# A change to a kernel

A Trainium2 kernel in Tile. Each change is traced through the code before it is run; then its result is given, and at the end why.

## The inputs

From the reference program:

~~~python
kernel_name = 'mk_sandwich_d2_jaxref_r8_be8f3e'
~~~

The reference program's inputs, by name, type and shape:

~~~text
L0_attn_x: float32 [4, 1024, 128]
L0_attn_Wqkv: float32 [384, 128]
L0_attn_Wout: float32 [128, 128]
L0_ffn_w_ln1: float32 [128]
L0_ffn_Wq: float32 [128, 1024]
L0_ffn_Wkva: float32 [128, 48]
L0_ffn_Wkvb: float32 [16, 512]
L0_ffn_Wo: float32 [1024, 128]
L0_ffn_w_ln2: float32 [128]
L0_ffn_Wgate: float32 [128, 8]
L0_ffn_expert_bias: float32 [8]
L0_ffn_Wg: float32 [8, 128, 64]
L0_ffn_Wu: float32 [8, 128, 64]
L0_ffn_Wd: float32 [8, 64, 128]
L0_ffn_sWg: float32 [1, 128, 64]
L0_ffn_sWu: float32 [1, 128, 64]
L0_ffn_sWd: float32 [1, 64, 128]
L1_attn_w_qkv: float32 [128, 384]
L1_ffn_U1: float32 [128, 32]
L1_ffn_V1: float32 [32, 512]
L1_ffn_b1: float32 [512]
L1_ffn_U2: float32 [512, 32]
L1_ffn_V2: float32 [32, 128]
L1_ffn_b2: float32 [128]
~~~

## The kernel

This version passes the check below. Parts that the changes do not touch are left out, as marked.

~~~python
import math
from collections import deque
from contextlib import ExitStack
import concourse.bass as bass
import concourse.tile as tile
from concourse import mybir
from concourse._compat import with_exitstack
from concourse.masks import make_identity
F32 = mybir.dt.float32
AF = mybir.ActivationFunctionType
ALU = mybir.AluOpType
AX = mybir.AxisListType
PSUM = bass.MemoryType.PSUM
P = 128
B, T, D = 4, 1024, 128
NT = T // P
H = 16
NG = 4
DK = 8
EPS = 1e-5
E, I = 8, 64
R = 16
NEG = -1e30
LEAST = -3e38
class Task:
    def __init__(self, gen):
        self.gen = gen
        self.done = False
    def piece(self):
        if not self.done and next(self.gen, self.gen) is self.gen:
            self.done = True
        return not self.done
    def finish(self):
        while self.piece():
            pass
@with_exitstack
def sandwich(ctx: ExitStack, tc: tile.TileContext, a: dict, out: bass.AP):
    nc = tc.nc
    ET = mybir.EngineType
    ctx.enter_context(tc.manual_schedule(engines={ET.PE, ET.Activation, ET.DVE, ET.Pool}))
    const = ctx.enter_context(tc.tile_pool(name="const", bufs=1))
    pool1 = ctx.enter_context(tc.tile_pool(name="pool1", bufs=1))
    pool2 = ctx.enter_context(tc.tile_pool(name="pool2", bufs=2))
    pool3 = ctx.enter_context(tc.tile_pool(name="pool3", bufs=3))
    pool4 = ctx.enter_context(tc.tile_pool(name="pool4", bufs=4))
    ps_s = ctx.enter_context(tc.tile_pool(name="ps_s", bufs=3, space=PSUM))
    ps_av = ctx.enter_context(tc.tile_pool(name="ps_av", bufs=1, space=PSUM))
    ps_m = ctx.enter_context(tc.tile_pool(name="ps_m", bufs=1, space=PSUM))
    def ctile(shape, name):
        return const.tile(shape, F32, tag=name, name=name)
    def load(shape, src, name):
        t = ctile(shape, name)
        nc.sync.dma_start(out=t, in_=src)
        return t
    def mtile(name):
        return ps_m.tile([P, 512], F32, tag="m", name=name)
    xs = []
    for b in range(B):
        xb = ctile([P, NT, D], f"x{b}")
# ... lines 60 to 62 left out
    wqkv_n = pool2.tile([P, 4, D], F32, tag="ta", name="wqkv_n")
# ... lines 64 to 68 left out
    stage = pool1.tile([P, 5 * 512], F32, tag="h", name="stage")
# ... lines 70 to 94 left out
    b1 = load([P, 4], a["L1_ffn_b1"].rearrange("(f p) -> p f", p=P), "b1")
    u2 = load([P, 4, 32], a["L1_ffn_U2"].rearrange("(f p) r -> p f r", p=P), "u2")
# ... lines 97 to 138 left out
    def prepare_weights():
# ... lines 140 to 164 left out
        blocks = pool1.tile([P, NG, 4, R], F32, tag="attT", name="blocks")
# ... lines 166 to 173 left out
        wqn_T = pool1.tile([P, NG, P], F32, tag="att", name="wqn_T")
        wqn = pool2.tile([P, NG, P], F32, tag="ta", name="wqn")
# ... lines 176 to 208 left out
        for s, w in ((0, w3q), (1, w3k)):
            nc.gpsimd.memset(w, 0.0)
            nc.gpsimd.tensor_copy(
                w[:, :, :, 0:DK], w3_n[:, s * D : (s + 1) * D].rearrange("p (g j d) -> p g j d", g=NG, j=4)
            )
        nc.gpsimd.tensor_copy(w3v, w3_n[:, 2 * D : 3 * D])
        nc.vector.tensor_scalar(swd, swd, 0.5, None, ALU.mult)
        yield
    def stats(src):
        mv = pool2.tile([P, NT, 2], F32, tag="mv", name="mv")
        for i in range(NT):
            st = pool3.tile([P, 6], F32, tag="st", name="st")
            nc.vector.bn_stats(st, src[:, i, :])
            nc.vector.bn_aggr(mv[:, i, :], st)
        return mv
    def inv_root(v):
        rs = pool3.tile([P, NT], F32, tag="rs", name="rs")
        nc.vector.tensor_scalar(rs, v, EPS, None, ALU.add)
        nc.gpsimd.tensor_tensor(rs, rs, minus_half, ALU.pow)
        return rs
    def spread(t):
        return t.unsqueeze(2).to_broadcast([P, NT, D])
    def normed(src, dst):
        mv = stats(src)
        rs = inv_root(mv[:, :, 1])
        nc.gpsimd.tensor_tensor(dst, src, spread(mv[:, :, 0]), ALU.subtract)
        nc.gpsimd.tensor_tensor(dst, dst, spread(rs), ALU.mult)
        return mv, rs
    def add_normed(b, y):
        t = pool2.tile([P, NT, D], F32, tag="xn", name="ynorm")
        normed(y, t)
        nc.gpsimd.tensor_tensor(xs[b], xs[b], t, ALU.add)
    def transposed(dst, src, c, weight=None, at=None):
        ps = mtile("ps_t")
        for i in range(4):
            nc.tensor.transpose(ps[:, i * P : (i + 1) * P], src[:, 4 * c + i, :], ident)
        at = 512 * c if at is None else at
        cols = slice(at, at + 512)
        if weight is None:
            nc.scalar.copy(dst[:, cols], ps)
        else:
            nc.scalar.activation(dst[:, cols], ps, AF.Copy, scale=weight)
    def new_xT(name, tag="xT"):
        return pool2.tile([P, T], F32, tag=tag, name=name)
    def normed_transposed(b, xT):
        xn = pool2.tile([P, NT, D], F32, tag="xn", name="xn")
        normed(xs[b], xn)
        yield
        for c in range(2):
            transposed(xT, xn, c)
            yield
    def project8(dst, w, g, xT, c, evacuate):
        cols = slice(512 * c, 512 * c + 512)
        ps = mtile("ps_p")
        nc.tensor.matmul(ps, lhsT=w[:, g].rearrange("p j r -> p (j r)"), rhs=xT[:, cols], start=True, stop=True)
        evacuate(dst[:, cols], ps)
    def values8(xT, w, g, evacuate):
        v = pool3.tile([P, NT, 4, 32], F32, tag="v", name="v")
        nc.gpsimd.memset(v[:, :, :, DK : DK + 1], 1.0)
        nc.gpsimd.memset(v[:, :, :, DK + 1 : 32], 0.0)
        ps = mtile("ps_v")
        for kt in range(NT):
            nc.tensor.matmul(
                ps[:, kt * 32 : (kt + 1) * 32], lhsT=xT[:, kt * P : (kt + 1) * P], rhs=w[:, 32 * g : 32 * g + 32],
                start=True, stop=True,
            )
        evacuate(v[:, :, :, 0:DK], ps[:, 0 : NT * 32].rearrange("p (t j d) -> p t j d", t=NT, j=4))
        return v
    def out_projection(attT, w, c, evacuate):
        ps = mtile("ps_o")
        n = w.shape[1]
        for i in range(4):
            tok = slice(i * P, (i + 1) * P)
            for g in range(n):
                nc.tensor.matmul(
                    ps[:, i * P : (i + 1) * P], lhsT=attT[:, g, tok], rhs=w[:, g, :], start=g == 0, stop=g == n - 1
                )
        evacuate(c, ps.rearrange("p (i e) -> p i e", i=4))
    def to_tokens(num, dst, width):
        ps = mtile("ps_a")
        for i in range(4):
            nc.tensor.transpose(ps[:, i * P : (i + 1) * P], num[:, i * P : (i + 1) * P], ident)
        ps4 = ps.rearrange("p (i j r) -> p i j r", i=4, j=4)
        rec = pool2.tile([P, 4, 4], F32, tag="rec3", name="rec3")
        nc.vector.reciprocal(rec, ps4[:, :, :, width])
        nc.vector.tensor_tensor(
            dst.rearrange("p i (j d) -> p i j d", j=4), ps4[:, :, :, 0:width],
            rec.unsqueeze(3).to_broadcast([P, 4, 4, width]), ALU.mult,
        )
    class First:
        width, has_max, scale = DK, False, 1.0
        def __init__(self, b):
            self.b = b
        def prepare(self, g):
            if g == 0:
                self.att = pool2.tile([P, NT, D], F32, tag="y", name="att1")
                self.xT = new_xT("xT1")
                self.unit = {}
                yield from normed_transposed(self.b, self.xT)
            if g % 2 == 0:
                self.qT = pool3.tile([P, 2, T], F32, tag="qT", name="qT")
                self.kT = pool2.tile([P, 2, T], F32, tag="kT", name="kT")
            qT, kT = self.qT[:, g % 2], self.kT[:, g % 2]
            scale = 1.0 / float(math.sqrt(DK))
            for c in range(2):
                project8(qT, w1q, g, self.xT, c, lambda o, i: nc.vector.tensor_scalar(o, i, scale, None, ALU.mult))
                yield
                project8(kT, w1k, g, self.xT, c, lambda o, i: nc.vector.tensor_copy(o, i))
                yield
            v = values8(self.xT, w1v, g, lambda o, i: nc.vector.tensor_copy(o, i))
            self.unit[g] = qT, kT, v
            yield
        def key_rows(self, g, pp, jj):
            qT, kT, v = self.unit[g]
            r = slice(32 * (2 * pp + jj), 32 * (2 * pp + jj) + 32)
            return qT[r], kT[r]
        def values(self, g, kt, j):
            return self.unit[g][2][:, kt, j, :]
        def clip(self, o):
            nc.vector.tensor_scalar(o, o, float(math.exp(10.0)), float(math.exp(-10.0)), ALU.min, ALU.max)
        def result(self, g, h):
            return self.att[:, 4 * h : 4 * h + 4, 32 * g : 32 * g + 32]
        def tail(self):
            b = self.b
            y = pool1.tile([P, NT, D], F32, tag="y1", name="y1")
            for c in range(2):
                attT = pool1.tile([P, 1, 512], F32, tag="attT", name="att1T")
                transposed(attT[:, 0], self.att, c, at=0)
                yield
                out_projection(attT, w1o, c, lambda c, ps: nc.vector.tensor_copy(y[:, 4 * c : 4 * c + 4, :], ps))
                yield
            add_normed(b, y)
            yield
    def roped(dst, w, w_sw, xT):
        for c in range(2):
            cols = slice(512 * c, 512 * c + 512)
            pa = mtile("pa")
            nc.tensor.matmul(pa, lhsT=w, rhs=xT[:, cols], start=True, stop=True)
            ta = pool2.tile([P, 512], F32, tag="ta", name="ta")
            nc.vector.tensor_tensor(ta, pa, cos[:, cols], ALU.mult)
            yield
            pb = mtile("pb")
            nc.tensor.matmul(pb, lhsT=w_sw, rhs=xT[:, cols], start=True, stop=True)
            tb = pool2.tile([P, 512], F32, tag="tb", name="tb")
            nc.vector.tensor_tensor(tb, pb, sin[:, cols], ALU.mult)
            nc.gpsimd.tensor_tensor(dst[:, cols], ta, tb, ALU.add)
            yield
    class Second:
        width, has_max, scale = R, True, 0.125
        def __init__(self, b):
            self.b = b
        def prepare(self, g):
            b = self.b
            if g == 0:
                self.unit = {}
                self.x0 = pool2.tile([P, NT, D], F32, tag="y", name="x0")
                mv, rs = normed(xs[b], self.x0)
                ms = pool2.tile([P, NT], F32, tag="ms", name="ms")
                nc.vector.tensor_tensor(ms, rs, rs, ALU.mult)
                nc.vector.tensor_tensor(ms, ms, mv[:, :, 1], ALU.mult)
                r2 = inv_root(ms)
                xr = pool2.tile([P, NT, D], F32, tag="xn", name="xr")
                nc.gpsimd.tensor_tensor(xr, self.x0, spread(r2), ALU.mult)
                yield
                self.xT = new_xT("xT2")
                for c in range(2):
                    transposed(self.xT, xr, c, wln1)
                    yield
                self.kT = pool2.tile([P, 2, T], F32, tag="kT", name="kT2")
                flat = lambda w: w.rearrange("p j r -> p (j r)")
                yield from roped(self.kT[:, 0], flat(wkr), flat(wkr_sw), self.xT)
                for pp in (1, 0):
                    nc.gpsimd.tensor_tensor(
                        self.kT[:, pp], self.kT[:, 0], m_row[:, pp : pp + 1].to_broadcast([P, T]), ALU.add
                    )
                yield
                self.v = pool2.tile([P, NT, 32], F32, tag="v2", name="v2l")
                nc.gpsimd.memset(self.v[:, :, R : R + 1], 1.0)
                nc.gpsimd.memset(self.v[:, :, R + 1 : 32], 0.0)
                ps = mtile("ps_v2")
                for kt in range(NT):
                    nc.tensor.matmul(
                        ps[:, kt * R : (kt + 1) * R], lhsT=self.xT[:, kt * P : (kt + 1) * P], rhs=wkva[:, 0:R],
                        start=True, stop=True,
                    )
                nc.scalar.copy(self.v[:, :, 0:R], ps[:, 0 : NT * R].rearrange("p (t c) -> p t c", t=NT))
                yield
            qT = pool3.tile([P, 2, T], F32, tag="qT", name="qT2")
            for pp in range(2):
                pair = 2 * g + pp
                yield from roped(
                    qT[:, pp], w2q[:, 2 * pair : 2 * pair + 2].rearrange("p h r -> p (h r)"),
                    wq_sw[:, 2 * pair : 2 * pair + 2].rearrange("p h r -> p (h r)"), self.xT,
                )
            self.unit[g] = qT
        def query_rows(self, g, pp, jj):
            r = slice(64 * jj, 64 * jj + 64)
            return self.unit[g][r, pp], self.kT[r, pp]
        key_rows = query_rows
        def values(self, g, kt, j):
            return self.v[:, kt, :]
        def clip(self, o):
            pass
        def negate(self, g, h, mx):
            neg = pool2.tile([P, 4, P], F32, tag="neg", name="neg")
            nc.gpsimd.memset(neg, 0.0)
            for pp in range(2):
                nc.vector.tensor_reduce(neg[:, :, R + pp : P : 64], mx[:, :, pp], AX.X, ALU.max, negate=True)
            yield
            ps = mtile("ps_n")
            for i in range(4):
                nc.tensor.transpose(ps[:, i * P : (i + 1) * P], neg[:, i, :], ident)
            qT = self.unit[g]
            cols = slice(512 * h, 512 * h + 512)
            for pp in range(2):
                nc.vector.tensor_tensor(qT[:, pp, cols], ps, qT[:, pp, cols], ALU.add)
            yield
        def result(self, g, h):
            if g == 0 and h == 0:
                self.att = pool1.tile([P, NT, H * R], F32, tag="att", name="att")
            return self.att[:, 4 * h : 4 * h + 4, 64 * g : 64 * g + 64]
        def tail(self):
            b = self.b
            x2 = self.x0
            def residual(c, ps):
                t = slice(4 * c, 4 * c + 4)
                nc.vector.tensor_tensor(x2[:, t, :], ps, x2[:, t, :], ALU.add)
            for c in range(2):
                attT = pool1.tile([P, 2, 512], F32, tag="attT", name="attT2")
                for s in range(2):
                    transposed(attT[:, s], self.att[:, :, s * P : (s + 1) * P], c, at=0)
                    yield
                out_projection(attT, w2o, c, residual)
                yield
            mv = stats(x2)
            ms = pool2.tile([P, NT], F32, tag="ms", name="ms")
            nc.vector.tensor_tensor(ms, mv[:, :, 0], mv[:, :, 0], ALU.mult)
            nc.vector.tensor_tensor(ms, ms, mv[:, :, 1], ALU.add)
            rs = inv_root(ms)
            xr = pool2.tile([P, NT, D], F32, tag="xn", name="xr2")
            nc.gpsimd.tensor_tensor(xr, x2, spread(rs), ALU.mult)
            yield
            xT = pool1.tile([P, T], F32, tag="xT4", name="xTe")
            for c in range(2):
                transposed(xT, xr, c, wln2)
                yield
            combT = []
            yield from gates(xT, combT)
            for c in range(2):
                cols = slice(512 * c, 512 * c + 512)
                h = pool1.tile([P, 5, 512], F32, tag="h", name="h")
                for pr in range(5):
                    n = P if pr < 4 else I
                    both = lambda w: w[:, 2 * pr : 2 * pr + 2].rearrange("p e i -> p (e i)")
                    pg = mtile("pg")
                    nc.tensor.matmul(
                        pg[0:n], lhsT=both(wg) if pr < 4 else swg, rhs=xT[:, cols], start=True, stop=True
                    )
                    th = pool2.tile([P, 512], F32, tag="ta", name="th")
                    nc.scalar.activation(th[0:n], pg[0:n], AF.Tanh, scale=0.5)
                    sg = pool2.tile([P, 512], F32, tag="tb", name="sg")
# ... lines 470 to 477 left out
                    else:
                        gu = pool2.tile([P, 512], F32, tag="ta", name="gu")
                        nc.vector.tensor_tensor(gu, sg, pu, ALU.mult)
                        yield
                        pc = mtile("pc")
                        nc.tensor.matmul(pc, lhsT=both(e_sel), rhs=combT[c][0:E], start=True, stop=True)
                        nc.vector.tensor_tensor(h[:, pr, :], gu, pc, ALU.mult)
                    yield
                py = mtile("py")
                for i in range(4):
                    tok = slice(i * P, (i + 1) * P)
                    for pr in range(4):
                        nc.tensor.matmul(py[:, tok], lhsT=h[:, pr, tok], rhs=wd[:, pr, :], start=pr == 0, stop=False)
                    nc.tensor.matmul(py[:, tok], lhsT=h[0:I, 4, tok], rhs=swd, start=False, stop=True)
                t = slice(4 * c, 4 * c + 4)
                nc.vector.tensor_tensor(
                    x2[:, t, :], py.rearrange("p (i e) -> p i e", i=4), x2[:, t, :], ALU.add
                )
                yield
            add_normed(b, x2)
            yield
    def gates(xT, combT):
        ps = mtile("ps_g")
        for i in range(NT):
            nc.tensor.matmul(
                ps[:, i * E : (i + 1) * E], lhsT=xT[:, i * P : (i + 1) * P], rhs=wgate, start=True, stop=True
            )
        g8 = lambda name: pool1.tile([P, NT, E], F32, tag=name, name=name)
        g1 = lambda name: pool1.tile([P, NT], F32, tag=name, name=name)
        over = lambda t: t.unsqueeze(2).to_broadcast([P, NT, E])
        lg = g8("lg")
        nc.vector.tensor_tensor(
            lg, ps[:, 0 : NT * E].rearrange("p (t e) -> p t e", t=NT),
            ebias.unsqueeze(1).to_broadcast([P, NT, E]), ALU.add,
        )
        yield
        top = g1("top")
        nc.vector.tensor_reduce(top, lg, AX.X, ALU.max)
        nc.vector.tensor_tensor(lg, lg, over(top), ALU.subtract)
        pe = g8("pe")
        nc.scalar.activation(pe, lg, AF.Exp)
        yield
        tot = g1("tot")
        nc.vector.tensor_reduce(tot, pe, AX.X, ALU.add)
        rtot = g1("rtot")
        nc.vector.reciprocal(rtot, tot)
        pr = g8("pr")
        nc.vector.tensor_tensor(pr, pe, over(rtot), ALU.mult)
        mine = pr.unsqueeze(3).to_broadcast([P, NT, E, E])
        other = pr.unsqueeze(2).to_broadcast([P, NT, E, E])
        gt = pool2.tile([P, NT, E, E], F32, tag="ta", name="gt")
        eq = pool2.tile([P, NT, E, E], F32, tag="tb", name="eq")
        nc.vector.tensor_tensor(gt, other, mine, ALU.is_gt)
        nc.vector.tensor_tensor(eq, other, mine, ALU.is_equal)
        yield
        nc.vector.tensor_tensor(eq, eq, tri.unsqueeze(1).to_broadcast([P, NT, E, E]), ALU.mult)
        nc.vector.tensor_tensor(gt, gt, eq, ALU.add)
        rank = g8("rank")
        nc.vector.tensor_reduce(rank, gt, AX.X, ALU.add)
        yield
        kept = g8("kept")
        nc.vector.tensor_scalar(kept, rank, 1.5, 0.5, ALU.is_lt, ALU.mult)
        nc.vector.tensor_tensor(kept, kept, pr, ALU.mult)
        two = g1("two")
        nc.vector.tensor_reduce(two, kept, AX.X, ALU.add)
        nc.vector.tensor_scalar(two, two, 2.0, None, ALU.mult)
        rtwo = g1("rtwo")
        nc.vector.reciprocal(rtwo, two)
        comb = g8("comb")
        nc.vector.tensor_tensor(comb, kept, over(rtwo), ALU.mult)
        yield
        for c in range(2):
            ps = mtile("ps_ct")
            for i in range(4):
                nc.tensor.transpose(ps[0:E, i * P : (i + 1) * P], comb[:, 4 * c + i, :], ident)
            combT.append(pool2.tile([33, 512], F32, tag="pT", name="combT"))
            nc.scalar.copy(combT[c][0:E], ps[0:E, :])
            yield
    class Third:
        width, has_max, scale = DK, True, float(1.0 / math.sqrt(DK))
        def __init__(self, b):
            self.b = b
        def prepare(self, g):
            if g == 0:
                self.unit = {}
                self.xT = new_xT("xT3")
                yield from normed_transposed(self.b, self.xT)
            if g % 2 == 0:
                self.qT = pool3.tile([P, 2, T], F32, tag="qT", name="qT3")
                self.kT = pool2.tile([P, 2, T], F32, tag="kT", name="kT3")
            qT, kT = self.qT[:, g % 2], self.kT[:, g % 2]
            for c in range(2):
                project8(qT, w3q, g, self.xT, c, lambda o, i: nc.scalar.copy(o, i))
                yield
                project8(
                    kT, w3k, g, self.xT, c, lambda o, i: nc.scalar.activation(o, i, AF.Identity, bias=one_row)
                )
                yield
            v = values8(self.xT, w3v, g, lambda o, i: nc.scalar.copy(o, i))
            self.unit[g] = qT, kT, v
            yield
        def query_rows(self, g, pp, jj):
            qT, kT, v = self.unit[g]
            r = slice(32 * (2 * pp + jj), 32 * (2 * pp + jj) + 32)
            return qT[r], kT[r]
        key_rows = query_rows
        def values(self, g, kt, j):
            return self.unit[g][2][:, kt, j, :]
        def clip(self, o):
            pass
        def negate(self, g, h, mx):
            neg = pool2.tile([P, 4, P], F32, tag="neg", name="neg")
            nc.gpsimd.memset(neg, 0.0)
            nc.vector.tensor_reduce(
                neg[:, :, DK:P:32], mx.rearrange("p t a j c -> p t (a j) c"), AX.X, ALU.max, negate=True
            )
            yield
            ps = mtile("ps_n")
            for i in range(4):
                nc.tensor.transpose(ps[:, i * P : (i + 1) * P], neg[:, i, :], ident)
            qT = self.unit[g][0]
            cols = slice(512 * h, 512 * h + 512)
            nc.vector.tensor_tensor(qT[:, cols], ps, qT[:, cols], ALU.add)
            yield
        def result(self, g, h):
            if g == 0 and h == 0:
                self.y = pool2.tile([P, NT, D], F32, tag="y", name="y3")
            return self.y[:, 4 * h : 4 * h + 4, 32 * g : 32 * g + 32]
        def tail(self):
            b = self.b
            add_normed(b, self.y)
            yield
            xT = pool1.tile([P, T], F32, tag="xT4", name="xT4")
            yield from normed_transposed(b, xT)
            y = pool1.tile([P, NT, D], F32, tag="y1", name="y4")
            for c in range(2):
                cols = slice(512 * c, 512 * c + 512)
                ps = mtile("ps_r")
                nc.tensor.matmul(ps[0:32, :], lhsT=u1, rhs=xT[:, cols], start=True, stop=True)
                pT = pool2.tile([33, 512], F32, tag="pT", name="pT")
                nc.scalar.copy(pT[0:32], ps[0:32, :])
                yield
                h = pool1.tile([P, 5, 512], F32, tag="h", name="h4")
                for f in range(4):
                    ph = mtile("ph")
                    nc.tensor.matmul(ph, lhsT=v1[:, f * P : (f + 1) * P], rhs=pT[0:32], start=True, stop=True)
                    nc.scalar.activation(h[:, f, :], ph, AF.Gelu_apprx_tanh, bias=b1[:, f : f + 1])
                    if f % 2:
                        yield
                pq = mtile("pq")
                for f in range(4):
                    nc.tensor.matmul(pq[0:32, :], lhsT=u2[:, f, :], rhs=h[:, f, :], start=f == 0, stop=f == 3)
                qT = pool2.tile([33, 512], F32, tag="pT", name="qT4")
                nc.gpsimd.memset(qT[32:33, :], 1.0)
                nc.scalar.copy(qT[0:32, :], pq[0:32, :])
                yield
                po = mtile("po")
                for i in range(4):
                    tok = slice(i * P, (i + 1) * P)
                    nc.tensor.matmul(po[:, tok], lhsT=qT[:, tok], rhs=v2, start=True, stop=True)
                nc.scalar.copy(y[:, 4 * c : 4 * c + 4, :], po.rearrange("p (i e) -> p i e", i=4))
                yield
            add_normed(b, y)
            nc.sync.dma_start(out=out[b].rearrange("(n p) d -> p n d", p=P), in_=xs[b])
            yield
    LAG = 2
    LEAD = 22
    EARLY = 30
    layers = [[L(b) for b in range(B)] for L in (First, Second, Third)]
    units = [(layer[b], g) for layer in layers for b in range(B) for g in range(NG)]
    prep = [Task(u.prepare(g)) for u, g in units]
    tails = {}
    urgent, behind = deque(), deque()
    behind.append(Task(prepare_weights()))
    negated = {}
    def need_tail(u):
        while u not in tails or not tails[u].done:
            behind[0].finish()
            behind.popleft()
    def need_prep(n):
        for i in range(n + 1):
            if prep[i].done:
                continue
            u, g = units[i]
            if g == 0 and i // NG > 1:
                need_tail(units[i - 2 * NG][0])
            prep[i].finish()
    def weight_tiles(n):
        u, g = units[n]
        state = {}
        for h in range(2):
            for kt in range(4 * h + 4):
                for pp in range(2):
                    yield n, h, kt, pp, state
    def max_tiles(n):
        mx = {}
        for h in range(2):
            for qt in range(4 * h, 4 * h + 4):
                for c in range(h + 1):
                    for pp in (1, 0):
                        yield n, h, qt, c, pp, mx
    def max_step(n, h, qt, c, pp, mx):
        u, g = units[n]
        need_prep(n)
        if h not in mx:
            mx[h] = pool2.tile([P, 4, 2, 2, h + 1], F32, tag=f"mx{h}", name="mx")
        w = min(512, (qt + 1) * P - 512 * c)
        ps = ps_s.tile([P, 2, 512], F32, tag="s", name="ps_q")
        for jj in range(2):
            q, k = u.query_rows(g, pp, jj)
            nc.tensor.matmul(
                ps[:, jj, 0:w], lhsT=q[:, qt * P : (qt + 1) * P], rhs=k[:, 512 * c : 512 * c + w],
                start=True, stop=True,
            )
        if c == h:
            diag = ps[:, :, w - P : w]
            nc.vector.tensor_tensor(diag, diag, cmask.unsqueeze(1).to_broadcast([P, 2, P]), ALU.add)
        nc.vector.tensor_reduce(mx[h][:, qt - 4 * h, pp, :, c], ps[:, :, 0:w], AX.X, ALU.max)
        if qt == 4 * h + 3 and c == h and pp == 0:
            negated[n, h] = Task(u.negate(g, h, mx[h]))
            urgent.append(negated[n, h])
    def products(n, h, kt, pp, state, pt, q0):
        u, g = units[n]
        last = 4 * h + 3
        if kt == 0 and pp == 0:
            state["acc"] = ps_av.tile([P, 512], F32, tag="av", name="av")
        acc = state["acc"]
        for jj in range(2):
            j = 2 * pp + jj
            nc.tensor.matmul(
                acc[32 * j : 32 * j + 32, q0:512], lhsT=u.values(g, kt, j), rhs=pt[:, jj, q0:512],
                start=kt == 0, stop=kt == last, tile_position=(0, 32 * j),
            )
        if kt == last and pp == 1:
            num = pool2.tile([P, 512], F32, tag="num", name="num")
            nc.scalar.copy(num, acc)
            def back():
                to_tokens(num, u.result(g, h), u.width)
                yield
            urgent.append(Task(back()))
            if g == NG - 1 and h == 1:
                urgent[-1].finish()
                tails[u] = Task(u.tail())
                behind.append(tails[u])
    def weight_step(n, h, kt, pp, state):
        u, g = units[n]
        need_prep(n)
        if u.has_max and not negated[n, h].done:
            negated[n, h].finish()
        q0 = max(0, kt * P - 512 * h)
        ps = ps_s.tile([P, 2, 512], F32, tag="s", name="ps_k")
        for jj in range(2):
            q, k = u.key_rows(g, pp, jj)
            nc.tensor.matmul(
                ps[:, jj, q0:512], lhsT=k[:, kt * P : (kt + 1) * P], rhs=q[:, 512 * h + q0 : 512 * h + 512],
                start=True, stop=True,
            )
        pt = pool4.tile([P, 2, 512], F32, tag="pt", name="pt")
        nc.scalar.activation(pt[:, :, q0:512], ps[:, :, q0:512], AF.Exp, scale=u.scale)
        u.clip(pt[:, :, q0:512])
        if kt >= 4 * h:
            nc.gpsimd.affine_select(
                out=pt[:, :, q0 : q0 + P], in_=pt[:, :, q0 : q0 + P], compare_op=ALU.is_ge, fill=0.0, base=0,
                pattern=[[0, 2], [1, P]], channel_multiplier=-1,
            )
        return pt, q0
    def other_step(at):
        while urgent and urgent[0].done:
            urgent.popleft()
        if urgent:
            urgent[0].piece()
            return
        for i, t in enumerate(prep):
            if not t.done:
                u, g = units[i]
                if at >= 24 * i - EARLY:
                    need_prep(i - 1)
                    before = units[i - 2 * NG][0]
                    if g == 0 and i // NG > 1 and (before not in tails or not tails[before].done):
                        break
                    t.piece()
                    return
                break
        while behind and behind[0].done:
            behind.popleft()
        if behind:
            behind[0].piece()
    weights = [w for n in range(len(units)) for w in weight_tiles(n)]
    maxima = [(24 * n + i, m) for n in range(len(units)) if units[n][0].has_max for i, m in enumerate(max_tiles(n))]
    maxima = deque(maxima)
    waiting = deque()
    for at, w in enumerate(weights):
        waiting.append((w, *weight_step(*w)))
        if maxima and maxima[0][0] <= at + LEAD:
            max_step(*maxima.popleft()[1])
        if len(waiting) > LAG:
            w, pt, q0 = waiting.popleft()
            products(*w, pt, q0)
        other_step(at)
    while waiting:
        w, pt, q0 = waiting.popleft()
        products(*w, pt, q0)
    for t in urgent:
        t.finish()
    for t in behind:
        t.finish()
_INS = [
    "L0_attn_x", "L0_attn_Wqkv", "L0_attn_Wout", "L0_ffn_w_ln1", "L0_ffn_Wq", "L0_ffn_Wkva", "L0_ffn_Wkvb",
# ... lines 786 to 789 left out
def _rope_tables(np):
    freqs = np.float32(1.0) / np.float32(100000.0) ** (np.arange(0, 32, 2, dtype=np.float32) / np.float32(32))
    ang = np.outer(freqs, np.arange(T, dtype=np.float32)).astype(np.float32)
    cos, sin = np.ones((2, 64, T), np.float32), np.zeros((2, 64, T), np.float32)
    for o in range(2):
        cos[:, 32 + o :: 2] = np.cos(ang)
        sin[:, 32 + o :: 2] = np.sin(ang) if o else -np.sin(ang)
    return cos.reshape(P, T), sin.reshape(P, T)
def kernel(**inputs):
# ... lines 799 to 805 left out
    for name, v in given.items():
        arrays[f"in_{name}_dram"] = v
        aps[name] = nc.dram_tensor(
            f"in_{name}_dram", v.shape, mybir.dt.from_np(v.dtype), kind="ExternalInput"
        ).ap()
    out = nc.dram_tensor("out_0_dram", (B, T, D), F32, kind="ExternalOutput").ap()
# ... lines 812 to 816 left out
~~~

## The check

Each version is built for the chip and then run in the instruction-level simulator with its race detector on. The run must end, and the outputs must be finite and agree with the reference within bounds. A version can fail by a data race, a semaphore race, a deadlock, NaN or inf, wrong values, a read of memory that it has not written, or a refusal by the build. The simulator fills memory that was never written with NaN and refuses most reads of bytes that still belong to an earlier tile. Tile gives a tile its slot at its first write; tiles of one tag take their slots in the order in which the code first writes them, while other ready work may be reordered; a deadlock over slots is found when the kernel is built.

## Change 1, to the kernel above

~~~diff
--- before.py
+++ after.py
@@ -26,13 +26,16 @@
     def __init__(self, gen):
         self.gen = gen
         self.done = False
-    def piece(self):
-        if not self.done and next(self.gen, self.gen) is self.gen:
+        self.ready = 0
+    def piece(self, step=0):
+        said = next(self.gen, self.gen)
+        if said is self.gen:
             self.done = True
-        return not self.done
+        else:
+            self.ready = step + 1 + (said or 0)
     def finish(self):
-        while self.piece():
-            pass
+        while not self.done:
+            self.piece()
 @with_exitstack
 def sandwich(ctx: ExitStack, tc: tile.TileContext, a: dict, out: bass.AP):
     nc = tc.nc
@@ -213,31 +216,42 @@
             )
         nc.gpsimd.tensor_copy(w3v, w3_n[:, 2 * D : 3 * D])
         nc.vector.tensor_scalar(swd, swd, 0.5, None, ALU.mult)
-        yield
-    def stats(src):
-        mv = pool2.tile([P, NT, 2], F32, tag="mv", name="mv")
+        nc.vector.tensor_scalar(u2, u2, 0.5, None, ALU.mult)
+        yield
+    def stats(src, mv):
         for i in range(NT):
             st = pool3.tile([P, 6], F32, tag="st", name="st")
             nc.vector.bn_stats(st, src[:, i, :])
             nc.vector.bn_aggr(mv[:, i, :], st)
-        return mv
+            if i % 2:
+                yield
+    def new_stats():
+        return pool4.tile([P, NT, 2], F32, tag="mv", name="mv")
     def inv_root(v):
-        rs = pool3.tile([P, NT], F32, tag="rs", name="rs")
+        rs = pool4.tile([P, NT], F32, tag="rs", name="rs")
         nc.vector.tensor_scalar(rs, v, EPS, None, ALU.add)
         nc.gpsimd.tensor_tensor(rs, rs, minus_half, ALU.pow)
         return rs
-    def spread(t):
-        return t.unsqueeze(2).to_broadcast([P, NT, D])
-    def normed(src, dst):
-        mv = stats(src)
+    def by_token(dst, src, t, op):
+        for c in range(2):
+            half = slice(4 * c, 4 * c + 4)
+            nc.gpsimd.tensor_tensor(
+                dst[:, half], src[:, half], t[:, half].unsqueeze(2).to_broadcast([P, 4, D]), op
+            )
+            yield
+    def normed(dst, src):
+        mv = new_stats()
+        yield from stats(src, mv)
         rs = inv_root(mv[:, :, 1])
-        nc.gpsimd.tensor_tensor(dst, src, spread(mv[:, :, 0]), ALU.subtract)
-        nc.gpsimd.tensor_tensor(dst, dst, spread(rs), ALU.mult)
-        return mv, rs
+        yield from by_token(dst, src, mv[:, :, 0], ALU.subtract)
+        yield from by_token(dst, dst, rs, ALU.mult)
     def add_normed(b, y):
         t = pool2.tile([P, NT, D], F32, tag="xn", name="ynorm")
-        normed(y, t)
-        nc.gpsimd.tensor_tensor(xs[b], xs[b], t, ALU.add)
+        yield from normed(t, y)
+        for c in range(2):
+            half = slice(4 * c, 4 * c + 4)
+            nc.gpsimd.tensor_tensor(xs[b][:, half], xs[b][:, half], t[:, half], ALU.add)
+            yield
     def transposed(dst, src, c, weight=None, at=None):
         ps = mtile("ps_t")
         for i in range(4):
@@ -252,8 +266,8 @@
         return pool2.tile([P, T], F32, tag=tag, name=name)
     def normed_transposed(b, xT):
         xn = pool2.tile([P, NT, D], F32, tag="xn", name="xn")
-        normed(xs[b], xn)
-        yield
+        yield from normed(xn, xs[b])
+        yield 1
         for c in range(2):
             transposed(xT, xn, c)
             yield
@@ -301,7 +315,6 @@
             self.b = b
         def prepare(self, g):
             if g == 0:
-                self.att = pool2.tile([P, NT, D], F32, tag="y", name="att1")
                 self.xT = new_xT("xT1")
                 self.unit = {}
                 yield from normed_transposed(self.b, self.xT)
@@ -327,6 +340,8 @@
         def clip(self, o):
             nc.vector.tensor_scalar(o, o, float(math.exp(10.0)), float(math.exp(-10.0)), ALU.min, ALU.max)
         def result(self, g, h):
+            if g == 0 and h == 0:
+                self.att = pool2.tile([P, NT, D], F32, tag="y", name="att1")
             return self.att[:, 4 * h : 4 * h + 4, 32 * g : 32 * g + 32]
         def tail(self):
             b = self.b
@@ -337,8 +352,7 @@
                 yield
                 out_projection(attT, w1o, c, lambda c, ps: nc.vector.tensor_copy(y[:, 4 * c : 4 * c + 4, :], ps))
                 yield
-            add_normed(b, y)
-            yield
+            yield from add_normed(b, y)
     def roped(dst, w, w_sw, xT):
         for c in range(2):
             cols = slice(512 * c, 512 * c + 512)
@@ -361,15 +375,18 @@
             b = self.b
             if g == 0:
                 self.unit = {}
-                self.x0 = pool2.tile([P, NT, D], F32, tag="y", name="x0")
-                mv, rs = normed(xs[b], self.x0)
+                mv = self.mv = new_stats()
+                yield from stats(xs[b], mv)
+                rs = self.rs = inv_root(mv[:, :, 1])
                 ms = pool2.tile([P, NT], F32, tag="ms", name="ms")
                 nc.vector.tensor_tensor(ms, rs, rs, ALU.mult)
                 nc.vector.tensor_tensor(ms, ms, mv[:, :, 1], ALU.mult)
                 r2 = inv_root(ms)
+                nc.vector.tensor_tensor(r2, r2, rs, ALU.mult)
                 xr = pool2.tile([P, NT, D], F32, tag="xn", name="xr")
-                nc.gpsimd.tensor_tensor(xr, self.x0, spread(r2), ALU.mult)
-                yield
+                yield from by_token(xr, xs[b], mv[:, :, 0], ALU.subtract)
+                yield from by_token(xr, xr, r2, ALU.mult)
+                yield 1
                 self.xT = new_xT("xT2")
                 for c in range(2):
                     transposed(self.xT, xr, c, wln1)
@@ -414,7 +431,7 @@
             nc.gpsimd.memset(neg, 0.0)
             for pp in range(2):
                 nc.vector.tensor_reduce(neg[:, :, R + pp : P : 64], mx[:, :, pp], AX.X, ALU.max, negate=True)
-            yield
+            yield 1
             ps = mtile("ps_n")
             for i in range(4):
                 nc.tensor.transpose(ps[:, i * P : (i + 1) * P], neg[:, i, :], ident)
@@ -429,7 +446,9 @@
             return self.att[:, 4 * h : 4 * h + 4, 64 * g : 64 * g + 64]
         def tail(self):
             b = self.b
-            x2 = self.x0
+            x2 = pool1.tile([P, NT, D], F32, tag="y1", name="x2")
+            yield from by_token(x2, xs[b], self.mv[:, :, 0], ALU.subtract)
+            yield from by_token(x2, x2, self.rs, ALU.mult)
             def residual(c, ps):
                 t = slice(4 * c, 4 * c + 4)
                 nc.vector.tensor_tensor(x2[:, t, :], ps, x2[:, t, :], ALU.add)
@@ -440,14 +459,15 @@
                     yield
                 out_projection(attT, w2o, c, residual)
                 yield
-            mv = stats(x2)
+            mv = new_stats()
+            yield from stats(x2, mv)
             ms = pool2.tile([P, NT], F32, tag="ms", name="ms")
             nc.vector.tensor_tensor(ms, mv[:, :, 0], mv[:, :, 0], ALU.mult)
             nc.vector.tensor_tensor(ms, ms, mv[:, :, 1], ALU.add)
             rs = inv_root(ms)
             xr = pool2.tile([P, NT, D], F32, tag="xn", name="xr2")
-            nc.gpsimd.tensor_tensor(xr, x2, spread(rs), ALU.mult)
-            yield
+            yield from by_token(xr, x2, rs, ALU.mult)
+            yield 1
             xT = pool1.tile([P, T], F32, tag="xT4", name="xTe")
             for c in range(2):
                 transposed(xT, xr, c, wln2)
@@ -494,8 +514,7 @@
                     x2[:, t, :], py.rearrange("p (i e) -> p i e", i=4), x2[:, t, :], ALU.add
                 )
                 yield
-            add_normed(b, x2)
-            yield
+            yield from add_normed(b, x2)
     def gates(xT, combT):
         ps = mtile("ps_g")
         for i in range(NT):
@@ -591,7 +610,7 @@
             nc.vector.tensor_reduce(
                 neg[:, :, DK:P:32], mx.rearrange("p t a j c -> p t (a j) c"), AX.X, ALU.max, negate=True
             )
-            yield
+            yield 1
             ps = mtile("ps_n")
             for i in range(4):
                 nc.tensor.transpose(ps[:, i * P : (i + 1) * P], neg[:, i, :], ident)
@@ -605,8 +624,8 @@
             return self.y[:, 4 * h : 4 * h + 4, 32 * g : 32 * g + 32]
         def tail(self):
             b = self.b
-            add_normed(b, self.y)
-            yield
+            yield from add_normed(b, self.y)
+            yield 1
             xT = pool1.tile([P, T], F32, tag="xT4", name="xT4")
             yield from normed_transposed(b, xT)
             y = pool1.tile([P, NT, D], F32, tag="y1", name="y4")
@@ -621,9 +640,16 @@
                 for f in range(4):
                     ph = mtile("ph")
                     nc.tensor.matmul(ph, lhsT=v1[:, f * P : (f + 1) * P], rhs=pT[0:32], start=True, stop=True)
-                    nc.scalar.activation(h[:, f, :], ph, AF.Gelu_apprx_tanh, bias=b1[:, f : f + 1])
-                    if f % 2:
-                        yield
+                    xb = pool2.tile([P, 512], F32, tag="ta", name="xb")
+                    nc.scalar.activation(xb, ph, AF.Identity, bias=b1[:, f : f + 1])
+                    sq = pool2.tile([P, 512], F32, tag="tb", name="sq")
+                    nc.scalar.activation(sq, ph, AF.Square, bias=b1[:, f : f + 1])
+                    nc.gpsimd.tensor_scalar(sq, sq, 0.044715, 1.0, ALU.mult, ALU.add)
+                    nc.gpsimd.tensor_tensor(sq, sq, xb, ALU.mult)
+                    yield 1
+                    nc.scalar.activation(sq, sq, AF.Tanh, scale=math.sqrt(2.0 / math.pi))
+                    nc.vector.scalar_tensor_tensor(h[:, f, :], sq, 1.0, xb, ALU.add, ALU.mult)
+                    yield
                 pq = mtile("pq")
                 for f in range(4):
                     nc.tensor.matmul(pq[0:32, :], lhsT=u2[:, f, :], rhs=h[:, f, :], start=f == 0, stop=f == 3)
@@ -637,12 +663,12 @@
                     nc.tensor.matmul(po[:, tok], lhsT=qT[:, tok], rhs=v2, start=True, stop=True)
                 nc.scalar.copy(y[:, 4 * c : 4 * c + 4, :], po.rearrange("p (i e) -> p i e", i=4))
                 yield
-            add_normed(b, y)
+            yield from add_normed(b, y)
             nc.sync.dma_start(out=out[b].rearrange("(n p) d -> p n d", p=P), in_=xs[b])
             yield
-    LAG = 2
+    LAG = 1
     LEAD = 22
-    EARLY = 30
+    EARLY = 32
     layers = [[L(b) for b in range(B)] for L in (First, Second, Third)]
     units = [(layer[b], g) for layer in layers for b in range(B) for g in range(NG)]
     prep = [Task(u.prepare(g)) for u, g in units]
@@ -662,13 +688,6 @@
             if g == 0 and i // NG > 1:
                 need_tail(units[i - 2 * NG][0])
             prep[i].finish()
-    def weight_tiles(n):
-        u, g = units[n]
-        state = {}
-        for h in range(2):
-            for kt in range(4 * h + 4):
-                for pp in range(2):
-                    yield n, h, kt, pp, state
     def max_tiles(n):
         mx = {}
         for h in range(2):
@@ -696,42 +715,42 @@
         if qt == 4 * h + 3 and c == h and pp == 0:
             negated[n, h] = Task(u.negate(g, h, mx[h]))
             urgent.append(negated[n, h])
-    def products(n, h, kt, pp, state, pt, q0):
+    def products(n, h, kt, state, pts, q0):
         u, g = units[n]
         last = 4 * h + 3
-        if kt == 0 and pp == 0:
+        if kt == 0:
             state["acc"] = ps_av.tile([P, 512], F32, tag="av", name="av")
         acc = state["acc"]
-        for jj in range(2):
-            j = 2 * pp + jj
+        for j in range(4):
             nc.tensor.matmul(
-                acc[32 * j : 32 * j + 32, q0:512], lhsT=u.values(g, kt, j), rhs=pt[:, jj, q0:512],
+                acc[32 * j : 32 * j + 32, q0:512], lhsT=u.values(g, kt, j), rhs=pts[j // 2][:, j % 2, q0:512],
                 start=kt == 0, stop=kt == last, tile_position=(0, 32 * j),
             )
-        if kt == last and pp == 1:
+        if kt == last:
             num = pool2.tile([P, 512], F32, tag="num", name="num")
             nc.scalar.copy(num, acc)
             def back():
+                yield 1
                 to_tokens(num, u.result(g, h), u.width)
-                yield
             urgent.append(Task(back()))
             if g == NG - 1 and h == 1:
                 urgent[-1].finish()
                 tails[u] = Task(u.tail())
                 behind.append(tails[u])
-    def weight_step(n, h, kt, pp, state):
+    def scores(n, h, kt, pps):
         u, g = units[n]
-        need_prep(n)
-        if u.has_max and not negated[n, h].done:
-            negated[n, h].finish()
         q0 = max(0, kt * P - 512 * h)
-        ps = ps_s.tile([P, 2, 512], F32, tag="s", name="ps_k")
-        for jj in range(2):
-            q, k = u.key_rows(g, pp, jj)
-            nc.tensor.matmul(
-                ps[:, jj, q0:512], lhsT=k[:, kt * P : (kt + 1) * P], rhs=q[:, 512 * h + q0 : 512 * h + 512],
-                start=True, stop=True,
-            )
+        tiles = [ps_s.tile([P, 2, 512], F32, tag="s", name="ps_k") for pp in pps]
+        for pp, ps in zip(pps, tiles):
+            for jj in range(2):
+                q, k = u.key_rows(g, pp, jj)
+                nc.tensor.matmul(
+                    ps[:, jj, q0:512], lhsT=k[:, kt * P : (kt + 1) * P], rhs=q[:, 512 * h + q0 : 512 * h + 512],
+                    start=True, stop=True,
+                )
+        return tiles, q0
+    def weigh(n, h, kt, ps, q0):
+        u, g = units[n]
         pt = pool4.tile([P, 2, 512], F32, tag="pt", name="pt")
         nc.scalar.activation(pt[:, :, q0:512], ps[:, :, q0:512], AF.Exp, scale=u.scale)
         u.clip(pt[:, :, q0:512])
@@ -740,43 +759,74 @@
                 out=pt[:, :, q0 : q0 + P], in_=pt[:, :, q0 : q0 + P], compare_op=ALU.is_ge, fill=0.0, base=0,
                 pattern=[[0, 2], [1, P]], channel_multiplier=-1,
             )
-        return pt, q0
-    def other_step(at):
+        return pt
+    def run_first(at):
         while urgent and urgent[0].done:
             urgent.popleft()
-        if urgent:
-            urgent[0].piece()
-            return
-        for i, t in enumerate(prep):
-            if not t.done:
-                u, g = units[i]
-                if at >= 24 * i - EARLY:
-                    need_prep(i - 1)
-                    before = units[i - 2 * NG][0]
-                    if g == 0 and i // NG > 1 and (before not in tails or not tails[before].done):
-                        break
-                    t.piece()
-                    return
-                break
+        for t in urgent:
+            if not t.done and t.ready <= at:
+                t.piece(at)
+                return True
+        i = next((i for i, t in enumerate(prep) if not t.done), None)
+        if i is None or at < 24 * i - (EARLY if i % NG else EARLY + 18) or prep[i].ready > at:
+            return False
+        if i % NG == 0 and i // NG > 1:
+            before = units[i - 2 * NG][0]
+            if before not in tails or not tails[before].done:
+                return False
+        prep[i].piece(at)
+        return True
+    def run_behind(at):
         while behind and behind[0].done:
             behind.popleft()
-        if behind:
-            behind[0].piece()
-    weights = [w for n in range(len(units)) for w in weight_tiles(n)]
-    maxima = [(24 * n + i, m) for n in range(len(units)) if units[n][0].has_max for i, m in enumerate(max_tiles(n))]
-    maxima = deque(maxima)
+        if behind and behind[0].ready <= at:
+            behind[0].piece(at)
+    maxima = deque(
+        (24 * n + i, m) for n in range(len(units)) if units[n][0].has_max for i, m in enumerate(max_tiles(n))
+    )
     waiting = deque()
-    for at, w in enumerate(weights):
-        waiting.append((w, *weight_step(*w)))
-        if maxima and maxima[0][0] <= at + LEAD:
-            max_step(*maxima.popleft()[1])
+    def next_products():
         if len(waiting) > LAG:
-            w, pt, q0 = waiting.popleft()
-            products(*w, pt, q0)
-        other_step(at)
+            products(*waiting.popleft())
+    at = 0
+    for n, (u, g) in enumerate(units):
+        need_prep(n)
+        for h in range(2):
+            if u.has_max and not negated[n, h].done:
+                negated[n, h].finish()
+            state = {}
+            for kt in range(4 * h + 4):
+                if not u.has_max:
+                    (a0, a1), q0 = scores(n, h, kt, (0, 1))
+                    done = run_first(at)
+                    pts = [weigh(n, h, kt, ps, q0) for ps in (a0, a1)]
+                    next_products()
+                    if not done:
+                        run_behind(at)
+                    for _ in range(2):
+                        at += 1
+                        if maxima and maxima[0][0] <= at + LEAD:
+                            max_step(*maxima.popleft()[1])
+                else:
+                    pts = []
+                    for pp in range(2):
+                        (ps,), q0 = scores(n, h, kt, (pp,))
+                        pts.append(weigh(n, h, kt, ps, q0))
+                        done = False
+                        if u.width == R:
+                            done = run_first(at)
+                        if maxima and maxima[0][0] <= at + LEAD:
+                            max_step(*maxima.popleft()[1])
+                        if pp == 0:
+                            next_products()
+                        if u.width != R:
+                            done = run_first(at)
+                        if u.width == R or not done or pp == 1:
+                            run_behind(at)
+                        at += 1
+                waiting.append((n, h, kt, state, pts, q0))
     while waiting:
-        w, pt, q0 = waiting.popleft()
-        products(*w, pt, q0)
+        products(*waiting.popleft())
     for t in urgent:
         t.finish()
     for t in behind:
~~~

### Trace

1. Hunks in order.
- `Task`: `ready` and a step argument.
- `prepare_weights`: halves `u2`.
- `stats`, `normed`, `by_token`, `add_normed`: now yield. Tags `mv` and `rs` move to `pool4`.
- First: `att` (tag `y`) is created in `result`.
- Second: keeps `self.mv` and `self.rs`, and builds `x2` (tag `y1`) in `tail`.
- Negates and some pieces: `yield 1`.
- Third `tail`: Gelu becomes Identity, Square, Tanh with tags `ta`, `tb`.
- `LAG` 2 to 1, `EARLY` 32, or 50 when g is 0.
- `products` takes one kt with two `pt` tiles. `scores` and `weigh` are split.
- Main loop: rewritten, with `run_first` and `run_behind`.

2. Gelu. `sq` = (x²·0.044715+1)·x, then tanh(√(2/π)·sq), and `h` = (tanh+1)·x, which is twice gelu. `nc.vector.tensor_scalar(u2, u2, 0.5, None, ALU.mult)` takes back the 2. GpSimd touches only SBUF tiles there, and `ph` is read by ScalarE alone. The values hold. Part of `prepare_weights` is left out, but its closing lines are printed.

3. Second's r2 is multiplied by rs and applied to x−mean, which equals x0·r2 of before. `x2` is rebuilt from `xs[b]`, which only `add_normed(b, ...)` changes, later in the same tail. Same numbers.

4. Tags `mv` and `rs`, 4 slots. While Second b+1 is prepared, live `rs` tiles are b's `self.rs`, b+1's `self.rs` and `r2`, so 3. The tail of b−1 must be done first, by `if before not in tails or not tails[before].done: return False`. There is room.

5. Tag `att`, one slot. Does batch b+1 write it before tail b has read it? Let A be the first step of batch b+1. The last entry of b is popped at A+2 (kt=1, pp=0) and the tail starts there in `run_behind`. Pieces 1 to 4 are `by_token`; the last read of `att` is piece 9, at A+10. The back task of (g=0, h=0) is also created at A+10, yields 1, and writes no earlier than A+13. Three steps are left, so the order is good.

6. Tag `m`, one slot. Every printed `mtile` is evacuated before its task's next yield. Some lines of Second's `tail` are left out and are not judged.

7. Tag `pt`, 4 slots. An entry in `waiting` holds two tiles, and `if len(waiting) > LAG` pops only at length 2. At kt=2 `waiting` is [0, 1], so 4 tiles are live when the fifth is written by the Exp in `weigh`. That Exp must wait for `products` of entry 0, which the code emits later. In the First branch, `run_first(at)` comes before `weigh` and `next_products()` directly after it. The TensorE queue ahead of those products holds only work emitted before the Exp, so there is no cycle there.

8. In the `has_max` branch the order at pp=0 is `weigh`, then (width R) `run_first`, then `max_step`, then `next_products()`. Question: can TensorE work placed between `weigh` and `next_products()` need something behind the blocked Exp? A plain `max_step` writes a third `s` tile whose slot was freed by earlier work, so TensorE passes. A plain `roped` piece has one matmul before its yield and also passes. But `max_step` opens with `need_prep(n)`, and that can finish a whole preparation.

9. Take unit 20 (Second, b=1, g=0). Its first maximum has key 480 and is popped when 480 <= at+22, so at=458. The First branch pops keys 384 to 406 at at=362 to 384, then the Second branch pops 407 at 385, so the alignment stands. Unit 19 starts at 456, hence 458 is h=0, kt=1, pp=0.

10. Is preparation 20 done by then? Preparation 19 may not begin before 24·19−32=424. It has two `roped` calls of 4 yields each plus the end, 9 pieces, so it ends at 432 or later. Preparation 20 starts at 433 or later, although its own limit is 430. Its pieces: stats 4, `by_token` 4, `yield 1`, two transposes, `roped` 4, kT 1, v 1, then `roped` 8 and the end, so 26, plus one idle step after `yield 1`. Steps 433 to 458 are 26 in all, one short even without urgent tasks. Urgent tasks take more: the negate with key 463 (unit 19, h=0) is created at 441 and takes 3 pieces, and the back of unit 18, h=0 is created at 442 and takes 2. Preparation 20 is unfinished at 458, with Q pieces still to come.

11. State at 458. `waiting` is [unit 18 h=1 kt=7, unit 19 h=0 kt=0], two `pt` tiles each, so all 4 slots are held. kt=6 was popped at 456. `weigh` for kt=1, pp=0 emits the Exp into a fifth `pt`, which waits for the products of kt=7. It also emits `affine_select` on GpSimd, since kt=1 >= 0, and that waits for the Exp.

12. `max_step` then runs `prep[20].finish()`. The remaining `roped` pieces emit `nc.gpsimd.tensor_tensor(dst[:, cols], ta, tb, ALU.add)` on GpSimd, behind that `affine_select`. The first maximum's matmul reads those rows of `qT`, so TensorE waits for the add. The products of kt=7 come after that matmul on TensorE. `manual_schedule` names PE, Activation, DVE and Pool, so their order is the code's.

13. The circle: Exp waits for a `pt` slot, which waits for the kt=7 products; these stand behind the maximum's matmul, which waits for the GpSimd add, which stands behind `affine_select`, which waits for the Exp. The two-slot `ta` tag would also stop VectorE after two undelivered tiles.

14. Could the old loop meet this? It held at most two waiting `pt` tiles plus the new one, 3 of 4, so its Exp never waited on later products. The pairing of tiles under `LAG = 1` makes the difference.

15. Remaining places. Tag `y` has at most two holders, and `y1` is used only by serial tails. `v`, `qT` and `kT` stay within 3, 3 and 2, since a batch's first preparation writes them after its normalisation pieces. Nothing there fails earlier.

16. Weighing: values, reads and other tags hold. The circle over the `pt` slots at step 458 follows from printed lines and counts and does not depend on timing. The forecast is a slot deadlock found when the kernel is built.

Verdict before the run: it deadlocks (chance of passing: 10 in 100).

### Result

The version deadlocked.

~~~text
DeadlockException: Deadlock detected!
Tile pt_4991 (needed by I-4992, InstActivation from kernel.py::755) is waiting for a slot of tag 'pt' (without tag= or offset=, a tile's tag is its name) of pool 'pool4' (bufs=4); all of that tag's slots are held by pt_4937, pt_4941, pt_4961, pt_4975.
Tile pb_5002 (needed by I-5003, InstMatmult from kernel.py::365) is waiting for a slot of tag 'm' of pool 'ps_m' (bufs=1); all of that tag's slots are held by pa_4998.
If the tiles on a line above must be live at the same time, raise bufs= for their tag or give some of them another tag.
  line 862, in kernel: with tile.TileContext(nc) as tc:
~~~

## Trying a fix

Steps 8 and 13 hold on the kind of circle, but the message is earlier than step 458. `pt_4937` and `pt_4941`, four numbers apart, are a First pair (tile, Exp, clip, `affine_select`): unit 15, kt=7. `pt_4961` and `pt_4975` are unit 16, kt=0, so `pt_4991` is kt=1, pp=0, at=386. Next come its select, the four numbers of `negate`, and key 408, whose `need_prep(17)` emits `pa_4998` and `pb_5002`. The memset of `neg` waits behind the select, VectorE waits for it, so `pa_4998` stays unread and `pb_5002` stops TensorE before the products of kt=7. The change put `next_products()` after `max_step`. It must precede the Exp. The First branch has no TensorE work between `weigh` and `next_products()`, so it stays.

~~~diff
--- before.py
+++ after.py
@@ -812,4 +812,6 @@
                     for pp in range(2):
                         (ps,), q0 = scores(n, h, kt, (pp,))
+                        if pp == 0:
+                            next_products()
                         pts.append(weigh(n, h, kt, ps, q0))
                         done = False
@@ -818,6 +820,4 @@
                         if maxima and maxima[0][0] <= at + LEAD:
                             max_step(*maxima.popleft()[1])
-                        if pp == 0:
-                            next_products()
                         if u.width != R:
                             done = run_first(at)
~~~

Popping before the Exp leaves one waiting pair, so both new `pt` tiles find slots released by instructions already emitted, whatever `need_prep` emits later. In Second, back tasks can start one piece sooner: `att` may be written at A+12, still after the tail's ninth piece at A+10. The other tags keep their counts. Faults beyond step 386 that this one hid, above all in the left-out lines, are the remaining risk. Chance of passing: 84 in 100.

The patched version passed the check.

The pass confirms that the slot circle is gone and nothing it hid fails; the patched version was not run on a chip. It cures the fault, and gives up queuing maxima and pieces ahead of the older products. "The change put `next_products()` after `max_step`" is false: the earlier loop already called `products` after `max_step`; new are the pairs, and the pieces of `run_first` ahead of the products, which put the `negate` memset there. "It must precede the Exp" is too strong: First's order, directly after `weigh`, leaves no TensorE work between.

## Why change 1 failed

The deciding rule comes from the code: `manual_schedule` keeps these engines in code order, and a tile's slot comes free only after its last use. A write may therefore wait for an instruction emitted later only if nothing emitted between them stops that instruction's engine. Before the change, single tiles were queued, at most three live in four slots, so the Exp had no such wait, even with `max_step` ahead of `products`.

On a chip. The build stops while the instructions are being ordered, so no program exists and nothing reaches a chip.

The trace in hindsight. The forecast was right. Steps 7, 8 and 11 decided it: four held `pt` slots, an Exp waiting on later products, and `need_prep` inside `max_step`. Step 16 puts "The circle over the `pt` slots at step 458", but the build stopped at step 386, at the same position (h=0, kt=1, pp=0) of unit 16, the first Second unit. Step 15, "Nothing there fails earlier", holds only for the tags it lists. Step 12's link through the `roped` add was not the one met: the ids fit the `negate` memset holding VectorE, and TensorE stopped before any matmul of that maximum. The patched version passes the whole build, so it meets no circle at 458 either; whether the failing version would have met one there was not run.

To carry over. When a software-pipelined queue changes from single tiles to pairs, count (entries waiting × tiles per entry) plus the new tiles against `bufs`. If the sum exceeds it, list what each in-order engine is given between the blocked write and the instruction that frees the slot.
